# A change to a kernel

A Trainium2 kernel in raw Bass for eight cores. Each change is traced through the code before it is run; then its result is given, and at the end why.

## The inputs

From the reference program:

~~~python
kernel_name = 'mk_macaron_d1_jaxref_1024_d0da2c'
~~~

The reference program's inputs, by name, type and shape, before any split over the cores:

~~~text
L0_attn_hidden_states: float32 [8, 4096, 1024]
L0_attn_w_q: float32 [1024, 1024]
L0_attn_w_k: float32 [1024, 1024]
L0_attn_w_v: float32 [1024, 1024]
L0_attn_w_o: float32 [1024, 1024]
L0_attn_gate: float32 [1]
L0_attn_memory: float32 [1024, 1024]
L0_attn_memory_norm: float32 [1024]
L0_ffn_cn_w1: float32 [1024, 1024]
L0_ffn_cn_b1: float32 [1024]
L0_ffn_cn_w2: float32 [1024, 512]
L0_ffn_cn_b2: float32 [512]
L0_ffn_cn_w3: float32 [512, 256]
L0_ffn_cn_b3: float32 [256]
L0_ffn_cn_w4: float32 [256, 1]
L0_ffn_cn_b4: float32 [1]
L0_ffn_gc_w1: float32 [1024, 512]
L0_ffn_gc_b1: float32 [512]
L0_ffn_gc_w2: float32 [512, 256]
L0_ffn_gc_b2: float32 [256]
L0_ffn_gc_w3: float32 [256, 1]
L0_ffn_gc_b3: float32 [1]
L0_ffn_adaptive_range: float32 [1]
~~~

## The kernel

This version passes the check below. Parts that the changes do not touch are left out, as marked.

~~~python
import numpy as np
from contextlib import ExitStack
import concourse.bass as bass
import concourse.mybir as mybir
from concourse.bass_utils import run_bass_kernel_spmd
F32 = mybir.dt.float32
BF16 = mybir.dt.bfloat16
AF = mybir.ActivationFunctionType
ALU = mybir.AluOpType
AX = mybir.AxisListType
D = 1024
SEQ = 4096
DT = 8
T = 512
NB = SEQ // T
NTT = 4
LN_EPS = 1e-5
EPS = 1e-6
P_B1, P_B2, P_B3, P_GB1, P_GB2, P_MN, P_W4, P_GW3 = 0, 8, 12, 14, 18, 20, 28, 30
# ... lines 20 to 23 left out
NG = 24
# ... lines 25 to 33 left out
def qk_key(n):
    return "QK", QK_ORDER[n // 16][n % 16 // 8], n // 16, n % 8
# ... lines 36 to 41 left out
class Signal:
# ... lines 43 to 47 left out
    def up(self, key, by=1):
        self.n += by
        self.counts[key] = self.n
        return self.sem, by
    def at(self, key):
        if self.final:
            return self.sem, self.counts[key]
        return self.sem, self.counts.get(key, 1)
    def now(self):
        return self.sem, self.n
class Banks:
# ... lines 59 to 62 left out
    def take(self, key):
        self.slots[key] = (self.n % 8, self.n // 8)
        self.n += 1
        return self.slots[key]
    def at(self, key):
        if self.final:
            return self.slots[key]
        return self.slots.get(key, (0, 0))
# ... lines 71 to 74 left out
def emit(plan, final):
# ... lines 76 to 78 left out
    def din(name, shape):
        return nc.dram_tensor(name, shape, F32, kind="ExternalInput").ap()
# ... lines 81 to 90 left out
    gw2 = din("gw2", [512, 256])
    packed = din("packed", [128, P_N])
# ... lines 93 to 99 stand in the diff
    def sb(name, shape, dt, off=None):
        n = int(np.prod(shape[1:])) * (4 if dt == F32 else 2)
        if off is None:
            off = top[0]
            top[0] += -(-n // 32) * 32
        return nc.alloc_sbuf_tensor_at(name, shape, dt, offset=off), off
    w1, _ = sb("w1", [128, DT, D], BF16)
    w2, _ = sb("w2", [128, DT, 512], BF16)
    w3, _ = sb("w3", [128, 4, 256], BF16)
    w4r, _ = sb("w4r", [128, 2, 128], BF16)
    gw3r, _ = sb("gw3r", [128, 2, 128], BF16)
    wq_sb, xa = sb("wq_sb", [128, DT, D], BF16)
    wk_sb, _ = sb("wk_sb", [128, DT, D], BF16)
    wvo, _ = sb("wvo", [128, DT, D], BF16)
    wmo, xa3 = sb("wmo", [128, DT, D], BF16)
    spill, _ = sb("spill", [128, 2, DT, T], BF16, xa)
    x0_ring, _ = sb("x0_ring", [128, 8, D], F32, xa + 16384)
    wv_st, _ = sb("wv_st", [128, DT, D], BF16, xa)
    wo_st, _ = sb("wo_st", [128, DT, D], BF16, xa + 16384)
    mem_st, _ = sb("mem_st", [128, DT, D], BF16, xa)
    gw1a, _ = sb("gw1a", [128, DT, 512], BF16, xa3)
    gw2a, _ = sb("gw2a", [128, 4, 256], BF16, xa3 + 8192)
    gw1c, _ = sb("gw1c", [128, DT, 512], BF16, xa + 16384)
    gw2c, _ = sb("gw2c", [128, 4, 256], BF16, xa + 16384 + 8192)
    s_f, sf = sb("s_f", [128, DT, D], F32)
    s_bf, sbf = sb("s_bf", [128, DT, D], BF16)
    u_a, _ = sb("u_a", [128, 2, DT, T], BF16, sf)
    v_a, _ = sb("v_a", [128, 2, DT, T], BF16, sf + 16384)
    u_c, _ = sb("u_c", [128, 2, DT, T], BF16, sf)
    v_c, _ = sb("v_c", [128, 2, DT, T], BF16, sf + 16384)
    p1_a, _ = sb("p1_a", [128, DT, T], BF16, sbf)
    h1_a, _ = sb("h1_a", [128, DT, T], BF16, sbf + 8192)
    p1_c, _ = sb("p1_c", [128, DT, T], BF16, sbf)
    h1_c, _ = sb("h1_c", [128, DT, T], BF16, sbf + 8192)
    xt, _ = sb("xt", [128, 2, DT, T], BF16)
    xr, _ = sb("xr", [128, 4, D], F32)
    xtok, _ = sb("xtok", [128, NTT, D], BF16)
    r0 = top[0]
    top[0] += 40960
    ffn = {}
    for ph in "AC":
        ffn[ph] = dict(
            w1n=sb("w1n_" + ph, [128, 4, D], BF16, r0 if ph == "A" else xa)[0],
            h2=sb("h2_" + ph, [128, 4, T], BF16, r0 + 16384)[0],
            h3=sb("h3_" + ph, [128, 2, T], BF16, r0 + 20480)[0],
            ctr=sb("ctr_" + ph, [128, 12, 32], F32, r0 + 22528)[0],
            kt=sb("kt_" + ph, [128, 2, T], F32, r0 + 32768)[0],
            xs=sb("xs_" + ph, [128, 4, T], BF16, r0 + 36864)[0],
            cbf=sb("cbf_" + ph, [128, T], BF16, r0 + 30720)[0],
            th=sb("th_" + ph, [128, 3, T], F32, r0 + 24576)[0])
    tq_a, _ = sb("tq_a", [128, 2, D], F32, r0 + 8192)
    tq_7, _ = sb("tq_7", [128, NTT, D], F32, sf)
    tq_c, _ = sb("tq_c", [128, NTT, D], F32, xa + 32768)
    ffn["A"].update(u=u_a, v=v_a, p1=p1_a, h1=h1_a)
    ffn["C"].update(u=u_c, v=v_c, p1=p1_c, h1=h1_c)
# ... lines 155 to 167 stand in the diff
    onesz, _ = sb("onesz", [128, 128], BF16)
    pack, _ = sb("pack", [128, P_N], F32)
    ones32, _ = sb("ones32", [128, 128], F32, r0 + 24576)
    iota_a, _ = sb("iota_a", [128, 128], F32, r0 + 28672)
    iota_b, _ = sb("iota_b", [128, 128], F32, r0 + 29696)
    half, _ = sb("half", [128, 2], F32)
    misc, _ = sb("misc", [128, 16], F32)
# ... lines 175 to 179 left out
    bnq, _ = sb("bnq", [128, 2, NTT, 4, 6], F32)
    mv, _ = sb("mv", [128, 2, NTT, 2], F32)
    st_r, _ = sb("st_r", [128, 32], F32)
    st_nm, _ = sb("st_nm", [128, 32], F32)
    st_nmr, _ = sb("st_nmr", [128, 32], F32)
    st_hr, _ = sb("st_hr", [128, 32], F32)
    st_ir, _ = sb("st_ir", [128, 32], F32, r0 + 24064)
    st_q, _ = sb("st_q", [128, 32], F32, r0 + 24192)
    st_mup, _ = sb("st_mup", [128, 32], F32, r0 + 24320)
    tmp, _ = sb("tmp", [128, 12, 4], F32)
    qsum, _ = sb("qsum", [128, NTT, 4], F32)
    ck, _ = sb("ck", [128, 3, NTT], F32, r0 + 24448)
    tk, _ = sb("tk", [128, 2, 8, NTT], F32)
    rlm, _ = sb("rlm", [128, 2, 2, NTT], F32, r0 + 35840)
    macc, _ = sb("macc", [128, DT, NB], F32)
    msum, _ = sb("msum", [128, DT], F32, r0 + 31744)
    m_bf, _ = sb("m_bf", [128, DT], BF16, r0 + 31776)
    h1g, _ = sb("h1g", [128, 4], BF16, r0 + 31808)
    h2g, _ = sb("h2g", [128, 2], BF16, r0 + 31840)
    zacc, _ = sb("zacc", [128, DT], F32, r0 + 35904)
    zf, _ = sb("zf", [128, DT], F32, r0 + 35936)
    assert top[0] <= 229344, top[0]
    ps = nc.alloc_psum_tensor("ps", [128, 8, 512], F32)
    def sem(name):
        return st.enter_context(nc.semaphore(name))
    def sig(name):
        return Signal(sem(name), plan.setdefault(name, {}), final)
    bank_full = [sem(f"bank_full{i}") for i in range(8)]
    bank_free = [sem(f"bank_free{i}") for i in range(8)]
    banks = Banks(plan.setdefault("banks", {}), final)
    const_ld = sig("const_ld")
    x0_ld = [sig(f"x0_ld{i}") for i in range(8)]
    xr_ld = [sig(f"xr_ld{i}") for i in range(4)]
    xr_st = [sig(f"xr_st{i}") for i in range(4)]
# ... lines 214 to 220 stand in the diff
    wv_ld = sig("wv_ld")
    mem_ld = sig("mem_ld")
# ... lines 223 to 227 left out
    misc_ok = sig("misc_ok")
# ... lines 229 to 234 stand in the diff
    pre_ok = sig("pre_ok")
# ... lines 236 to 238 left out
    tok_ok = sig("tok_ok")
    x_ok = sig("x_ok")
    xs_ok = sig("xs_ok")
    tq_ok = sig("tq_ok")
    zinit_ok = sig("zinit_ok")
# ... lines 244 to 251 stand in the diff
    def spread_buffer(ph, b, tt):
# ... lines 253 to 261 left out
    def full_at(key):
        bk, use = banks.at(key)
        return bank_full[bk], use + 1
    def freed_at(key):
        bk, use = banks.at(key)
        return bank_free[bk], use + 1
    def tensor_program(te):
        def take(key):
            bk, use = banks.take(key)
            if use:
                te.wait_ge(bank_free[bk], use)
            return bk
        def transposes(ph, b):
            for bk2 in range(4):
                bk = take(("T", ph, b, bk2))
                dst = ps[:, bk, :].bitcast(BF16)
                for half_ in range(2):
                    dt = 2 * bk2 + half_
                    for tt in range(NTT):
                        if bk2 == 0 and half_ == 0:
                            te.wait_ge(*xn_ok.at((ph, b, tt)))
                        i = te.transpose(out=dst[:, half_ * T + tt * 128:half_ * T + tt * 128 + 128],
                                         in_=xtok[:, tt, dt * 128:(dt + 1) * 128],
                                         identity=idb[:, :])
                i.then_inc(bank_full[bk], 1)
# ... lines 287 to 339 left out
        def gnet(ph, layer):
            g1, g2 = (gw1a, gw2a) if ph == "A" else (gw1c, gw2c)
            bk = take(("G", ph, layer))
            if layer == 1:
                te.wait_ge(*gw_ld.at(ph))
                te.wait_ge(*msum_ok.at(ph))
                for et in range(4):
                    for dt in range(DT):
                        i = te.matmul(out=ps[:, bk, et:et + 1], lhsT=g1[:, dt, et * 128:(et + 1) * 128],
                                      rhs=m_bf[:, dt:dt + 1], start=(dt == 0), stop=(dt == DT - 1),
                                      skip_group_check=True)
            elif layer == 2:
                te.wait_ge(*freed_at(("G", ph, 1)))
                for et in range(2):
                    for kt in range(4):
                        i = te.matmul(out=ps[:, bk, et:et + 1], lhsT=g2[:, kt, et * 128:(et + 1) * 128],
                                      rhs=h1g[:, kt:kt + 1], start=(kt == 0), stop=(kt == 3),
                                      skip_group_check=True)
            else:
                te.wait_ge(*freed_at(("G", ph, 2)))
                for kt in range(2):
                    i = te.matmul(out=ps[:, bk, 0:1], lhsT=gw3r[:, kt, :], rhs=h2g[:, kt:kt + 1],
                                  start=(kt == 0), stop=(kt == 1), skip_group_check=True)
            i.then_inc(bank_full[bk], 1)
# ... lines 364 to 374 left out
        def value_group(b, g):
# ... lines 376 to 386 left out
            i.then_inc(bank_full[bk], 1)
        def qk_group(b, which, et):
            if b == 0 and et == 0:
                te.wait_ge(*wqk_ld["qk".index(which)].at("ld"))
            w_sb = wq_sb if which == "q" else wk_sb
            bk = take(("QK", which, b, et))
            for dt in range(DT):
# ... lines 394 to 408 stand in the diff
            for jt in range(NTT):
                bk = take(("A", b, jt))
                n = T - jt * 128
                for dt in range(DT):
                    i = te.matmul(out=ps[:, bk, 0:n], lhsT=sk[:, dt, jt * 128:(jt + 1) * 128],
                                  rhs=sq[:, dt, jt * 128:T], start=(dt == 0), stop=(dt == DT - 1))
                i.then_inc(bank_full[bk], 1)
# ... lines 416 to 429 stand in the diff
                te.wait_ge(*freed_at(("F", "m", 14)))
                te.wait_ge(*freed_at(("F", "m", 15)))
            if tt == 0 and eh == 0:
                te.wait_ge(*freed_at(("QK", "q", b, DT - 1)))
# ... lines 434 to 439 left out
        def local_out(b, tt, eh):
# ... lines 441 to 449 left out
            for jt in range(tt + 1):
                o = A_OFF[jt] + (tt - jt) * 128
                i = te.matmul(out=ps[:, bk, :], lhsT=a_t[:, o:o + 128],
                              rhs=v_sb[:, jt, eh * T:(eh + 1) * T],
                              start=(b == 0 and jt == 0), stop=(jt == tt))
            i.then_inc(bank_full[bk], 1)
# ... lines 456 to 462 stand in the diff
                              rhs=v_sb[:, jt, eh * T:(eh + 1) * T],
                              start=(jt == 0), stop=(jt == NTT - 1))
            i.then_inc(bank_full[bk], 1)
# ... lines 466 to 473 left out
                    fold_group("v" if b == 2 else "m", g)
# ... lines 475 to 490 stand in the diff
                  start=True, stop=True).then_inc(bank_full[bk], 1)
        for b in range(NB):
            transposes("P", b)
# ... lines 494 to 503 left out
        for layer in (1, 2, 3):
            gnet("A", layer)
        for b in range(NB):
            for k in range(3):
                if b > 0 or k > 0:
# ... lines 509 to 522 stand in the diff
            denominators(b)
# ... lines 524 to 528 left out
            if b < NB - 1:
                for g in range(16):
# ... lines 531 to 537 stand in the diff
    def scalar_program(s):
        def normalize(ph, b, tt):
# ... lines 540 to 549 stand in the diff
                src, scale, bias = x0_ring[:, i % 8, :], st_r[:, i:i + 1], st_nmr[:, i:i + 1]
            elif ph == "A":
                s.wait_ge(*x_ok.at((ph, i)))
# ... lines 553 to 577 stand in the diff
        def k_group(ph, b, g):
            et = g // 3
            if g % 3 != 0:
                return
            bk, use = banks.at(("UV", ph, b, g))
            if et >= 2:
                s.wait_ge(*freed_at(("UV", ph, b, g - 4)))
            elif b > 0:
                s.wait_ge(*freed_at(("UV", ph, b - 1, NG + g - 4)))
            s.wait_ge(bank_full[bk], use + 1)
            s.activation(out=ffn[ph]["kt"][:, et % 2, :], in_=ps[:, bk, :],
                         func=AF.Copy).then_inc(bank_free[bk], 1)
# ... lines 590 to 603 left out
        def gelu1(ph, b, k, p):
# ... lines 605 to 610 left out
            if p == 0 and ph == "C" and b == 0 and k == 0:
                s.wait_ge(*full_at(("PL", NB - 1, 3, 1)))
# ... lines 613 to 620 stand in the diff
                s.activation(out=ffn[ph]["h2"][:, et, :], in_=ps[:, bk, :], func=AF.Gelu,
                             bias=pack[:, P_B2 + et:P_B2 + et + 1]).then_inc(bank_free[bk], 1)
        def gelu3(ph, b, k):
            for et in range(2):
                bk, use = banks.at(("L3", ph, b, k, et))
                s.wait_ge(bank_full[bk], use + 1)
                s.activation(out=ffn[ph]["h3"][:, et, :], in_=ps[:, bk, :], func=AF.Gelu,
                             bias=pack[:, P_B3 + et:P_B3 + et + 1]).then_inc(bank_free[bk], 1)
# ... lines 629 to 635 left out
        def gnet(ph, layer):
            bk, use = banks.at(("G", ph, layer))
            s.wait_ge(bank_full[bk], use + 1)
            if layer == 1:
                for et in range(4):
                    i = s.activation(out=h1g[:, et:et + 1], in_=ps[:, bk, et:et + 1], func=AF.Gelu,
                                     bias=pack[:, P_GB1 + et:P_GB1 + et + 1])
            elif layer == 2:
                for et in range(2):
                    i = s.activation(out=h2g[:, et:et + 1], in_=ps[:, bk, et:et + 1], func=AF.Gelu,
                                     bias=pack[:, P_GB2 + et:P_GB2 + et + 1])
            else:
                i = s.activation(out=gtan[ph], in_=ps[:, bk, 0:1], func=AF.Tanh, scale=0.5,
                                 bias=gb3h)
            i.then_inc(bank_free[bk], 1)
        def fold_group(which, g):
# ... lines 652 to 655 left out
            dst = wvo if which == "v" else wmo
# ... lines 657 to 672 left out
        def cycle(ph, b, k):
# ... lines 674 to 683 left out
            if ph == "A" and b > 1 and k == 0:
# ... lines 685 to 692 stand in the diff
            gelu3(ph, b, k)
# ... lines 694 to 704 stand in the diff
                spread(ph, b - 1, 3)
                if ph == "A":
                    normalize("A", b - 1, 2)
        def elu(b, which, et):
            n = qk_index(which, b, et)
# ... lines 710 to 726 stand in the diff
            s.activation(out=s_bf[:, dt, eh * T:(eh + 1) * T], in_=s_f[:, dt, eh * T:(eh + 1) * T],
                         func=AF.Copy).then_inc(*sbf_ok.up((b, g)))
        nc.scalar.preload_act_table_set("gelu_and_others")
        s.wait_ge(*const_ld.at("pack"))
        s.activation(out=tg, in_=pack[:, P_GATE:P_GATE + 1], func=AF.Tanh,
                     scale=0.5).then_inc(*gate_ok.up("gate"))
# ... lines 733 to 756 left out
        normalize("A", NB - 2, 3)
# ... lines 758 to 764 stand in the diff
                for et in range(DT):
                    elu(b, which, et)
                if b == 0 and which == "k":
                    for tt in range(NTT):
# ... lines 769 to 784 stand in the diff
            for k in range(3):
                cycle("C", b, k)
        for tt in range(NTT):
            spread("C", NB - 1, tt)
    def vector_program(v):
        def step(i):
            i.then_inc(*dve_seq.up(dve_seq.n))
            v.wait_ge(*dve_seq.now())
        def statistics(ph, b, tt):
            if tt == 0 and b >= 2:
                v.wait_ge(*stat2_ok.at((ph, b - 2)))
            elif tt == 0 and ph == "B":
                v.wait_ge(*stat2_ok.at(("P", NB - 2 + b)))
            if ph == "P":
                v.wait_ge(*x0_ld[(4 * b + tt) % 8].at(4 * b + tt))
                src = x0_ring[:, (4 * b + tt) % 8, :]
            else:
                v.wait_ge(*freed_at(("PL", b, tt, 1)))
                src = xr[:, tt, :]
            for q in range(4):
                i = v.bn_stats(out=bnq[:, b % 2, tt, q, :], in_=src[:, q * 256:(q + 1) * 256])
            step(i)
            v.bn_aggr(out=mv[:, b % 2, tt, :],
                      in_=bnq[:, b % 2, tt, :, :]).then_inc(*bn_ok.up((ph, b, tt)))
# ... lines 809 to 826 stand in the diff
                i.then_inc(bank_free[bk], 1)
        def uv_group(ph, b, g):
# ... lines 829 to 834 left out
            v.wait_ge(bank_full[bk], use + 1)
# ... lines 836 to 840 left out
            else:
                v.tensor_tensor(out=ffn[ph]["v"][:, b % 2, et, :], in0=ps[:, bk, :],
                                in1=ffn[ph]["kt"][:, et % 2, :],
                                op=ALU.add).then_inc(bank_free[bk], 1)
        def feature_sums(ph, b):
            if ph == "A" and b < 2:
                v.wait_ge(*freed_at(("T", "P", b, 1)))
                v.wait_ge(*freed_at(("T", "P", b, 3)))
            else:
                v.wait_ge(*xt_ld[b % 2].at((ph, b)))
            if b > 0:
                v.wait_ge(*full_at(("UV", ph, b - 1, NG - 3)))
            elif ph == "C":
                v.wait_ge(*full_at(("D", NB - 1)))
            x, xs = xt[:, b % 2], ffn[ph]["xs"]
            v.tensor_tensor(out=xs[:, 0:2, :], in0=x[:, 0:2, :], in1=x[:, 4:6, :], op=ALU.add)
            v.tensor_tensor(out=xs[:, 2:4, :], in0=x[:, 6:8, :], in1=x[:, 2:4, :],
                            op=ALU.add).then_inc(*xs_ok.up((ph, b)))
        def prepare_w1(ph):
# ... lines 860 to 862 left out
            else:
                v.wait_ge(*freed_at(("QK", "q", NB - 1, DT - 1)))
# ... lines 865 to 869 left out
            if ph == "A":
                step(i)
                v.tensor_tensor(out=w1[:, 4:6, :], in0=w1[:, 4:6, :], in1=w1[:, 0:2, :],
                                op=ALU.subtract)
# ... lines 874 to 882 stand in the diff
        def coupling_offset(ph):
            v.wait_ge(*freed_at(("G", ph, 3)))
            v.tensor_scalar(out=c0[ph], in0=gtan[ph], scalar1=ar7, scalar2=0.1, op0=ALU.mult,
                            op1=ALU.add).then_inc(*c0_ok.up(ph))
            v.wait_ge(*c0_ok.at(ph))
        def token_couplings(ph, b):
            v.wait_ge(*freed_at(("L4", ph, b, 2)))
            if b > 0:
                v.wait_ge(*tok_ok.at((ph, b - 1)))
# ... lines 892 to 936 left out
        def fold_group(which, g):
# ... lines 938 to 941 left out
            dst = wvo if which == "v" else wmo
# ... lines 943 to 968 left out
        def elu(b, which, et):
# ... lines 970 to 974 left out
            if which == "q":
                v.scalar_tensor_tensor(out=sq[:, et, :], in0=ps[:, bk, :], scalar=1.0,
                                       in1=ebuf[:, n % 2, :], op0=ALU.add,
# ... lines 978 to 1002 stand in the diff
                v.wait_ge(bank_full[bk], use + 1)
                v.tensor_tensor(out=a_t[:, A_OFF[jt]:A_OFF[jt] + n], in0=ps[:, bk, 0:n],
                                in1=mask[:, 0:n], op=ALU.mult).then_inc(bank_free[bk], 1)
            if b == 0:
                for tt in range(NTT):
# ... lines 1008 to 1022 stand in the diff
            step(v.tensor_scalar(out=rlm[:, 0, 1, :], in0=rlm[:, 1, 1, :], scalar1=gact,
# ... lines 1024 to 1026 left out
            if b < NB - 1:
                if b == 0:
# ... lines 1029 to 1037 stand in the diff
                    x = xr[:, tt, eh * T:(eh + 1) * T]
                    bk, use = banks.at(("PM", b, tt, eh))
                    v.wait_ge(bank_full[bk], use + 1)
                    v.scalar_tensor_tensor(out=x, in0=ps[:, bk, :], scalar=rlm[:, 0, 1, tt:tt + 1],
                                           in1=x, op0=ALU.mult, op1=ALU.add).then_inc(bank_free[bk], 1)
                    v.wait_ge(bank_free[bk], use + 1)
                    bk, use = banks.at(("PL", b, tt, eh))
                    v.wait_ge(bank_full[bk], use + 1)
# ... lines 1046 to 1082 left out
        bk, use = banks.at(("ACTIVE",))
# ... lines 1084 to 1111 left out
                    cycle("A", b, k)
        token_couplings("A", NB - 1)
# ... lines 1114 to 1131 stand in the diff
            combine("C", NB - 1, tt)
    def gpsimd_program(g):
        def step(i):
            i.then_inc(*pool_seq.up(pool_seq.n))
            g.wait_ge(*pool_seq.now())
        def tt_(o, a, b, op):
            step(g.tensor_tensor(out=o, in0=a, in1=b, op=op))
        def ts_(o, a, s1, s2, op0, op1=None):
            if op1 is None:
                step(g.tensor_scalar(out=o, in0=a, scalar1=s1, scalar2=None, op0=op0))
            else:
                step(g.tensor_scalar(out=o, in0=a, scalar1=s1, scalar2=s2, op0=op0, op1=op1))
        def statistics(ph, b):
            c = slice(4 * b, 4 * b + 4)
            mean, var = mv[:, b % 2, :, 0], mv[:, b % 2, :, 1]
            t0, t1, t2 = tmp[:, 0, :], tmp[:, 1, :], tmp[:, 2, :]
            g.wait_ge(*bn_ok.at((ph, b, NTT - 1)))
            ts_(t0, var, LN_EPS, None, ALU.add)
            tt_(st_r[:, c], t0, half[:, 0:1].broadcast_to([128, 4]), ALU.pow)
            ts_(st_nm[:, c], mean, -1.0, None, ALU.mult)
# ... lines 1152 to 1170 stand in the diff
            t = [tmp[:, i, :] for i in range(12)]
            g.wait_ge(*ctr_ok.at((ph, b)))
            g.wait_ge(*c0_ok.at(ph))
            if b > 1:
                g.wait_ge(*x_ok.at((ph, 4 * (b - 2) + 3)))
                if ph == "A":
                    g.wait_ge(*xn_ok.at((ph, b - 2, 3)))
# ... lines 1178 to 1210 left out
            g.tensor_scalar(out=o[7], in0=o[0], scalar1=1.0, scalar2=None,
                            op0=ALU.mult).then_inc(*tok_ok.up((ph, b)))
        def store_tile(ph, b, tt):
            dst = {"A": x1_d, "B": x2_d, "C": out}[ph]
            i = 4 * b + tt
# ... lines 1216 to 1232 stand in the diff
                            in_=src[t * 128:(t + 1) * 128, :]).then_inc(*signal.up(key, 16))
        g.iota(iota_a[:, :], [[1, 128]], channel_multiplier=0,
# ... lines 1235 to 1240 left out
        g.memset(qsum[:, :, :], 0.0).then_inc(*iota_ok.up("iota"))
# ... lines 1242 to 1245 left out
        statistics("P", 1)
        load(gw1a, gw1, DT, gw_ld, "A", 512)
        load(gw2a, gw2, 4, gw_ld, "A", 256)
# ... lines 1249 to 1256 stand in the diff
        g.wait_ge(*spill_st[1].at(NB - 1))
        load(wv_st, wv, DT, wv_ld, "ld", D)
        for b in range(1, NB + 1):
# ... lines 1260 to 1265 stand in the diff
                load(mem_st, memT, DT, mem_ld, "ld", D)
            if b == 5:
# ... lines 1268 to 1270 left out
            if b == 6:
# ... lines 1272 to 1288 stand in the diff
                store_tile("C", b - 1, 3)
            for tt in range(3 if b < NB - 1 else NTT):
                store_tile("C", b, tt)
        for tt in range(NTT):
            g.wait_ge(*xr_st[tt].at(xr_item("C", 4 * (NB - 1) + tt)))
    def sync_program(q):
# ... lines 1295 to 1306 left out
        def load_xt(ph, b):
            src = {"A": xn1_d, "B": xn2_d, "C": xn3_d}[ph]
            n = xt_item(ph, b) - 2
            if n < NB:
                q.wait_ge(*freed_at(("UV", "A", n, NG - 1)))
            elif n < 2 * NB:
                q.wait_ge(*freed_at(("QK", QK_ORDER[n - NB][1], n - NB, DT - 1)))
            else:
# ... lines 1315 to 1327 stand in the diff
                q.wait_ge(*xn_ok.at(("P", (i - 8) // 4, i % 4)))
            q.dma_start(out=x0_ring[:, i % 8, :],
                        in_=hs[i * 128:(i + 1) * 128, :]).then_inc(*x0_ld[i % 8].up(i, 16))
        load_tiles("A", 0)
        load_xt("A", 2)
        load_xt("A", 3)
        for b in range(1, NB):
            if b + 3 < NB:
                load_xt("A", b + 3)
            elif b < NB - 1:
                load_xt("B", b + 3 - NB)
# ... lines 1339 to 1344 stand in the diff
                load_xt("C", b + 2 - NB)
        load_tiles("C", 0)
# ... lines 1347 to 1350 left out
            load_tiles("C", b)
# ... lines 1352 to 1397 left out
~~~

## The check

Each version is built for the chip and then run in the instruction-level simulator with its race detector on. The run must end, and the outputs must be finite and agree with the reference within bounds. A version can fail by a data race, a semaphore race, a deadlock, NaN or inf, wrong values, a read of memory that it has not written, or a refusal by the build. The simulator fills memory that was never written with NaN and refuses most reads of bytes that still belong to an earlier tile. The race detector takes semaphore waits and drains, with what follows from them, as order. Queue order serves between TensorE's matmuls and transposes, except in the row-tile case below; on another engine it does not order a compute instruction's write after an earlier compute instruction's read, whatever the distance. It also counts as data races, when nothing orders them, two engines on one PSUM bank and 32-partition quadrant, reads included; two matmuls from different row tiles of one tiling mode into one bank and quadrant; and two Pool instructions in which different Q7 cores both read or both write the same 16 partitions, the cores being counted from each operand's start partition. A wait on an engine's compute instruction covers its earlier compute instructions. Most reads of SBUF or PSUM bytes last written under another tensor's name are refused, padding included.

## Change 1, to the kernel above

~~~diff
--- before.py
+++ after.py
@@ -93,7 +93,8 @@
     out = nc.dram_tensor("out", [SEQ, D], F32, kind="ExternalOutput").ap()
     xn1_d = nc.dram_tensor("xn1_d", [NB, 128, DT, T], BF16, kind="Internal").ap()
     xn2_d = nc.dram_tensor("xn2_d", [NB, T, D], BF16, kind="Internal").ap()
-    xn3_d = nc.dram_tensor("xn3_d", [NB, 128, DT, T], BF16, kind="Internal").ap()
+    xn3_d = nc.dram_tensor("xn3_d", [NB, T, D], BF16, kind="Internal").ap()
+    sk_d = nc.dram_tensor("sk_d", [NB - 1, D, T], BF16, kind="Internal").ap()
     x1_d = nc.dram_tensor("x1_d", [SEQ, D], F32, kind="Internal").ap()
     x2_d = nc.dram_tensor("x2_d", [SEQ, D], F32, kind="Internal").ap()
     top = [1152]
@@ -155,13 +156,10 @@
     v_sb, _ = sb("v_sb", [128, NTT, D], BF16, r0)
     skt, _ = sb("skt", [128, NTT, D], BF16, r0 + 8192)
     sk, _ = sb("sk", [128, DT, T], BF16, r0 + 16384)
-    stage3, _ = sb("stage3", [128, DT, T], BF16, r0 + 16384)
     sq, _ = sb("sq", [128, DT, T], BF16, r0 + 24576)
     a_t, _ = sb("a_t", [128, 1280], BF16, r0 + 32768)
     ebuf, _ = sb("ebuf", [128, 2, T], BF16, r0 + 36864)
-    den_sb, _ = sb("den_sb", [128, T], F32, r0 + 36864)
-    zmn, _ = sb("zmn", [128, DT, 128], BF16, r0 + 38912)
-    dtr, _ = sb("dtr", [128, NTT, 32], F32, r0 + 35328)
+    zmn, _ = sb("zmn", [128, DT, 2], BF16, r0 + 38912)
     A_OFF = [0, 512, 896, 1152]
     idb, _ = sb("idb", [128, 128], BF16)
     mask, _ = sb("mask", [128, T], BF16)
@@ -214,7 +212,9 @@
     xt_ld = [sig(f"xt_ld{i}") for i in range(2)]
     spill_st = [sig(f"spill_st{i}") for i in range(2)]
     xn2_st = [sig(f"xn2_st{i}") for i in range(4)]
-    xn_st = sig("xn_st")
+    xn3_st = [sig(f"xn3_st{i}") for i in range(4)]
+    sk_st = sig("sk_st")
+    skt_ld = sig("skt_ld")
     w1_ld = sig("w1_ld")
     w2_ld = sig("w2_ld")
     gw_ld = sig("gw_ld")
@@ -229,6 +229,7 @@
     bn_ok = sig("bn_ok")
     stat_ok = sig("stat_ok")
     stat2_ok = sig("stat2_ok")
+    nrm_ok = sig("nrm_ok")
     xn_ok = sig("xn_ok")
     w1n_ok = sig("w1n_ok")
     mul_ok = sig("mul_ok")
@@ -244,8 +245,6 @@
     msum_ok = sig("msum_ok")
     c0_ok = sig("c0_ok")
     e_ok = sig("e_ok")
-    den_ok = sig("den_ok")
-    dtr_ok = sig("dtr_ok")
     rlm_ok = sig("rlm_ok")
     zmn_ok = sig("zmn_ok")
     sbf_ok = sig("sbf_ok")
@@ -394,15 +393,16 @@
                 i = te.matmul(out=ps[:, bk, :], lhsT=w_sb[:, dt, et * 128:(et + 1) * 128],
                               rhs=xt[:, b % 2, dt, :], start=(dt == 0), stop=(dt == DT - 1))
             i.then_inc(bank_full[bk], 1)
-        def sk_transposes(b):
-            te.wait_ge(*freed_at(("QK", "k", b, DT - 1)))
-            for tt in range(NTT):
-                bk = take(("ST", b, tt))
-                dst = ps[:, bk, :].bitcast(BF16)
-                for dt in range(DT):
-                    i = te.transpose(out=dst[:, dt * 128:(dt + 1) * 128],
-                                     in_=sk[:, dt, tt * 128:(tt + 1) * 128], identity=idb[:, :])
-                i.then_inc(bank_full[bk], 1)
+        def token_sums(b):
+            bk = take(("M", b))
+            for dt in range(DT):
+                for tt in range(NTT):
+                    if dt == 0:
+                        te.wait_ge(*xn_ok.at(("B", b, tt)))
+                    i = te.matmul(out=ps[:, bk, dt:dt + 1], lhsT=xtok[:, tt, dt * 128:(dt + 1) * 128],
+                                  rhs=onesz[:, 0:1], start=(tt == 0), stop=(tt == NTT - 1),
+                                  skip_group_check=True)
+            i.then_inc(bank_full[bk], 1)
         def scores(b):
             te.wait_ge(*freed_at(("QK", "q", b, DT - 1)))
             te.wait_ge(*freed_at(("QK", "k", b, DT - 1)))
@@ -416,14 +416,16 @@
         def denominators(b):
             bk = take(("D", b))
             te.wait_ge(*zmn_ok.at(b))
-            for dt in range(DT):
-                te.matmul(out=ps[:, bk, :], lhsT=zmn[:, dt, :], rhs=sq[:, dt, :],
-                          start=(dt == 0), stop=False)
-            for jt in range(NTT):
-                te.wait_ge(*freed_at(("A", b, jt)))
-                n = T - jt * 128
-                i = te.matmul(out=ps[:, bk, jt * 128:T], lhsT=onesz[:, :],
-                              rhs=a_t[:, A_OFF[jt]:A_OFF[jt] + n], start=False, stop=(jt == NTT - 1))
+            for tt in range(NTT):
+                o = ps[:, bk, 2 * tt:2 * tt + 2]
+                for dt in range(DT):
+                    te.matmul(out=o, lhsT=sq[:, dt, tt * 128:(tt + 1) * 128], rhs=zmn[:, dt, :],
+                              start=(dt == 0), stop=False, skip_group_check=True)
+                te.wait_ge(*freed_at(("A", b, tt)))
+                for jt in range(tt + 1):
+                    a = A_OFF[jt] + (tt - jt) * 128
+                    i = te.matmul(out=o, lhsT=a_t[:, a:a + 128], rhs=onesz[:, 0:2], start=False,
+                                  stop=(jt == tt), skip_group_check=True)
             i.then_inc(bank_full[bk], 1)
         def memory_out(b, tt, eh):
             if b == 0 and tt == 0 and eh == 0:
@@ -456,7 +458,7 @@
         def state_group(b, g):
             dt, eh = g // 2, g % 2
             if g == 0:
-                te.wait_ge(*freed_at(("ST", b, NTT - 1)))
+                te.wait_ge(*skt_ld.at(b))
             bk = take(("S", b, g))
             for jt in range(NTT):
                 i = te.matmul(out=ps[:, bk, :], lhsT=skt[:, jt, dt * 128:(dt + 1) * 128],
@@ -475,16 +477,10 @@
         def cycle(ph, b, k):
             layer2(ph, b, k)
             filler(ph, b, k, 0)
-            if ph == "C" and b == 0 and k == 0:
-                gnet("C", 1)
             layer3(ph, b, k)
             filler(ph, b, k, 1)
-            if ph == "C" and b == 0 and k == 0:
-                gnet("C", 2)
             layer4(ph, b, k)
             filler(ph, b, k, 2)
-            if ph == "C" and b == 0 and k == 0:
-                gnet("C", 3)
         bk = take(("ACTIVE",))
         te.wait_ge(*misc_ok.at("mn"))
         te.matmul(out=ps[:, bk, 0:1], lhsT=ones32[:, :], rhs=mnp,
@@ -509,14 +505,12 @@
                     cycle("A", b, k)
         for b in range(NB):
             if b > 0:
-                transposes("B", b - 1)
+                token_sums(b - 1)
                 for g in range(8):
                     value_group(b, g)
             for which in QK_ORDER[b]:
                 for et in range(DT):
                     qk_group(b, which, et)
-            if b < NB - 1:
-                sk_transposes(b)
             scores(b)
             memory_out(b, 0, 0)
             memory_out(b, 0, 1)
@@ -531,7 +525,10 @@
                     state_group(b, g)
         for g in range(NG):
             uv_group("C", 0, g)
-        transposes("B", NB - 1)
+            if g == 11:
+                token_sums(NB - 1)
+            if g in (13, 16, 19):
+                gnet("C", (13, 16, 19).index(g) + 1)
         for b in range(NB):
             for k in range(3):
                 cycle("C", b, k)
@@ -540,10 +537,12 @@
             i = 4 * b + tt
             if ph == "A" and b > 0:
                 s.wait_ge(*xn2_st[tt].at(b - 1))
-            elif ph == "B" and b == 0:
-                s.wait_ge(*xn2_st[tt].at(NB - 1))
+            elif ph == "B":
+                s.wait_ge(*(xn3_st[tt].at(b - 1) if b > 0 else xn2_st[tt].at(NB - 1)))
+                if b > 0 and tt == 0:
+                    s.wait_ge(*full_at(("M", b - 1)))
             elif tt == 0 and (ph, b) != ("P", 0):
-                s.wait_ge(*full_at(("T", ph, b - 1, 3) if b > 0 else ("T", "P", NB - 1, 3)))
+                s.wait_ge(*full_at(("T", "P", b - 1 if ph == "P" else NB - 1, 3)))
             if ph == "P":
                 s.wait_ge(*x0_ld[i % 8].at(i))
                 s.wait_ge(*stat_ok.at((ph, b)))
@@ -553,25 +552,20 @@
                 src, scale, bias = (xr[:, tt, :], tk[:, b % 2, 5, tt:tt + 1],
                                     tk[:, b % 2, 6, tt:tt + 1])
             else:
-                s.wait_ge(*stat_ok.at((ph, b)))
+                s.wait_ge(*nrm_ok.at((b, tt)))
                 src, scale, bias = xr[:, tt, :], st_r[:, i:i + 1], st_nmr[:, i:i + 1]
             s.activation(out=xtok[:, tt, :], in_=src, func=AF.Identity, scale=scale,
                          bias=bias).then_inc(*xn_ok.up((ph, b, tt)))
         def transposed(ph, b):
             if ph == "P" and b >= 4:
                 s.wait_ge(*spill_st[b % 2].at(b - 2))
-            if ph == "B" and b > 0:
-                s.wait_ge(*xn_st.at((ph, b - 1)))
             for bk2 in range(2):
                 bk, use = banks.at(("T", ph, b, bk2))
                 src = ps[:, bk, :].bitcast(BF16)
                 s.wait_ge(bank_full[bk], use + 1)
                 for half_ in range(2):
                     dt = 2 * bk2 + half_
-                    if ph == "P":
-                        dst = xt[:, b, dt, :] if b < 2 else spill[:, b % 2, dt, :]
-                    else:
-                        dst = stage3[:, dt, :]
+                    dst = xt[:, b, dt, :] if b < 2 else spill[:, b % 2, dt, :]
                     i = s.activation(out=dst, in_=src[:, half_ * T:(half_ + 1) * T],
                                      func=AF.Copy, accum_out=macc[:, dt, b:b + 1])
                 i.then_inc(bank_free[bk], 1)
@@ -613,8 +607,6 @@
             s.activation(out=pair(ffn[ph]["h1"], p), in_=src,
                          func=AF.Gelu).then_inc(*h1_ok.up((ph, b, k, p)))
         def gelu2(ph, b, k):
-            if ph == "C" and b == 0 and k == 0:
-                s.wait_ge(*xn_st.at(("B", NB - 1)))
             for et in range(4):
                 bk, use = banks.at(("L2", ph, b, k, et))
                 s.wait_ge(bank_full[bk], use + 1)
@@ -685,8 +677,6 @@
                 normalize("A", b - 2, 3)
             gelu2(ph, b, k)
             filler(ph, b, k, 0)
-            if ph == "C" and b == 0 and k == 0:
-                gnet("C", 1)
             if k == 2 and b + 1 < NB:
                 for p in range(3):
                     gelu1(ph, b + 1, 0, p)
@@ -694,11 +684,7 @@
             filler(ph, b, k, 1)
             if k == 2 and b + 1 < NB:
                 gelu1(ph, b + 1, 0, 3)
-            if ph == "C" and b == 0 and k == 0:
-                gnet("C", 2)
             tanh4(ph, b, k)
-            if ph == "C" and b == 0 and k == 0:
-                gnet("C", 3)
             if b > 0 and k < 2:
                 spread(ph, b - 1, 2 * k)
             if b > 0 and k == 2:
@@ -710,17 +696,9 @@
             bk, use = banks.at(("QK", which, b, et))
             if n >= 2:
                 s.wait_ge(*freed_at(qk_key(n - 2)))
-            if b > 0 and n % 16 == 0:
-                s.wait_ge(*dtr_ok.at(b - 1))
             s.wait_ge(bank_full[bk], use + 1)
             s.activation(out=ebuf[:, n % 2, :], in_=ps[:, bk, :],
                          func=AF.Exp).then_inc(*e_ok.up(n))
-        def denominators(b):
-            bk, use = banks.at(("D", b))
-            s.wait_ge(bank_full[bk], use + 1)
-            s.wait_ge(*freed_at(qk_key(16 * b + 15)))
-            s.activation(out=den_sb[:, :], in_=ps[:, bk, :],
-                         func=AF.Copy).then_inc(bank_free[bk], 1)
         def state_group(b, g):
             dt, eh = g // 2, g % 2
             s.wait_ge(*freed_at(("S", b, g)))
@@ -758,7 +736,6 @@
         nc.scalar.preload_act_table_set("exp_and_others")
         for b in range(NB):
             if b > 0:
-                transposed("B", b - 1)
                 for g in range(8):
                     value_group(b, g)
             for which in QK_ORDER[b]:
@@ -769,16 +746,19 @@
                         spread("A", NB - 1, tt)
                     for tt in range(NTT):
                         normalize("A", NB - 1, tt)
-            denominators(b)
             for tt in range(NTT):
+                if b == NB - 1 and tt == NTT - 1:
+                    k_group("C", 0, 0)
+                    k_group("C", 0, 3)
                 normalize("B", b, tt)
             if b < NB - 1:
                 for g in range(16):
                     state_group(b, g)
         nc.scalar.preload_act_table_set("gelu_and_others")
-        for g in range(NG):
+        for g in range(6, NG):
             k_group("C", 0, g)
-        transposed("B", NB - 1)
+            if g in (13, 16, 19):
+                gnet("C", (13, 16, 19).index(g) + 1)
         for p in range(4):
             gelu1("C", 0, 0, p)
         for b in range(NB):
@@ -809,18 +789,13 @@
         def transposed(ph, b):
             if ph == "P" and b >= 4:
                 v.wait_ge(*spill_st[b % 2].at(b - 2))
-            if ph == "B" and b > 0:
-                v.wait_ge(*xn_st.at((ph, b - 1)))
             for bk2 in range(2, 4):
                 bk, use = banks.at(("T", ph, b, bk2))
                 src = ps[:, bk, :].bitcast(BF16)
                 v.wait_ge(bank_full[bk], use + 1)
                 for half_ in range(2):
                     dt = 2 * bk2 + half_
-                    if ph == "P":
-                        dst = xt[:, b, dt, :] if b < 2 else spill[:, b % 2, dt, :]
-                    else:
-                        dst = stage3[:, dt, :]
+                    dst = xt[:, b, dt, :] if b < 2 else spill[:, b % 2, dt, :]
                     i = v.tensor_scalar(out=dst, in0=src[:, half_ * T:(half_ + 1) * T],
                                         scalar1=1.0, scalar2=0.0, op0=ALU.mult, op1=ALU.add,
                                         accum_out=macc[:, dt, b:b + 1])
@@ -874,9 +849,16 @@
                 i = v.tensor_tensor(out=w1[:, 2:4, :], in0=w1[:, 2:4, :], in1=w1[:, 6:8, :],
                                     op=ALU.subtract)
             i.then_inc(*w1n_ok.up(ph))
+        def token_sums(b):
+            bk, use = banks.at(("M", b))
+            v.wait_ge(bank_full[bk], use + 1)
+            v.tensor_copy(out=macc[:, :, b], in_=ps[:, bk, 0:DT]).then_inc(bank_free[bk], 1)
         def mean_of_tokens(ph):
-            v.wait_ge(*freed_at(("T", "P" if ph == "A" else "B", NB - 1, 1)))
-            v.wait_ge(*freed_at(("T", "P" if ph == "A" else "B", NB - 1, 3)))
+            if ph == "A":
+                v.wait_ge(*freed_at(("T", "P", NB - 1, 1)))
+                v.wait_ge(*freed_at(("T", "P", NB - 1, 3)))
+            else:
+                v.wait_ge(*freed_at(("M", NB - 1)))
             step(v.tensor_reduce(out=msum[:, :], in_=macc[:, :, :], axis=AX.X, op=ALU.add))
             v.tensor_scalar(out=m_bf[:, :], in0=msum[:, :], scalar1=1.0 / SEQ, scalar2=None,
                             op0=ALU.mult).then_inc(*msum_ok.up(ph))
@@ -978,25 +960,18 @@
                                        op1=ALU.max).then_inc(bank_free[bk], 1)
             else:
                 if et == 0:
-                    v.wait_ge(*(xn_st.at(("B", b - 1)) if b else tok_ok.at(("A", NB - 1))))
+                    v.wait_ge(*(sk_st.at(b - 1) if b else tok_ok.at(("A", NB - 1))))
                 v.scalar_tensor_tensor(out=sk[:, et, :], in0=ps[:, bk, :], scalar=1.0,
                                        in1=ebuf[:, n % 2, :], op0=ALU.add, op1=ALU.max,
                                        accum_out=zacc[:, et:et + 1]).then_inc(bank_free[bk], 1)
         def attention(b):
             if b == 0:
                 step(v.memset(zmn[:, :, :], 0.0))
-                v.tensor_copy(out=zmn[:, :, 1:128:32],
-                              in_=pack[:, P_MN:P_MN + DT].unsqueeze(2).broadcast_to([128, DT, 4])
-                              ).then_inc(*zmn_ok.up(0))
+                v.tensor_copy(out=zmn[:, :, 1],
+                              in_=pack[:, P_MN:P_MN + DT]).then_inc(*zmn_ok.up(0))
             for which in QK_ORDER[b]:
                 for et in range(DT):
                     elu(b, which, et)
-            if b < NB - 1:
-                for tt in range(NTT):
-                    bk, use = banks.at(("ST", b, tt))
-                    v.wait_ge(bank_full[bk], use + 1)
-                    v.tensor_copy(out=skt[:, tt, :],
-                                  in_=ps[:, bk, :].bitcast(BF16)).then_inc(bank_free[bk], 1)
             for jt in range(NTT):
                 bk, use = banks.at(("A", b, jt))
                 n = T - jt * 128
@@ -1008,15 +983,12 @@
                     combine("A", NB - 1, tt)
             if b == NB - 1:
                 prepare_w1("C")
-            v.wait_ge(*freed_at(("D", b)))
-            for q in range(4):
-                i = v.transpose(out=dtr[32 * q:32 * q + 32, :, :],
-                                in_=den_sb[32 * q:32 * q + 32, :].rearrange(
-                                    "p (a t) -> p a t", t=128)[:, :, 32 * q:32 * q + 32])
-            i.then_inc(*dtr_ok.up(b))
-            v.wait_ge(*dtr_ok.at(b))
-            step(v.tensor_scalar(out=rlm[:, 0, :, :], in0=dtr[:, :, 0:2].rearrange("p t c -> p c t"),
-                                 scalar1=EPS, scalar2=None, op0=ALU.max))
+            bk, use = banks.at(("D", b))
+            v.wait_ge(bank_full[bk], use + 1)
+            v.tensor_scalar(out=rlm[:, 0, :, :],
+                            in0=ps[:, bk, 0:2 * NTT].rearrange("p (t c) -> p c t", c=2),
+                            scalar1=EPS, scalar2=None, op0=ALU.max).then_inc(bank_free[bk], 1)
+            v.wait_ge(bank_free[bk], use + 1)
             step(v.reciprocal(out=rlm[:, 1, :, :], in_=rlm[:, 0, :, :]))
             v.tensor_scalar(out=rlm[:, 0, 0, :], in0=rlm[:, 1, 0, :], scalar1=omg,
                             scalar2=None, op0=ALU.mult)
@@ -1029,9 +1001,7 @@
                     step(v.tensor_copy(out=zf[:, :], in_=zacc[:, :]))
                 else:
                     step(v.tensor_tensor(out=zf[:, :], in0=zf[:, :], in1=zacc[:, :], op=ALU.add))
-                v.tensor_copy(out=zmn[:, :, 0:128:32],
-                              in_=zf[:, :].unsqueeze(2).broadcast_to([128, DT, 4])
-                              ).then_inc(*zmn_ok.up(b + 1))
+                v.tensor_copy(out=zmn[:, :, 0], in_=zf[:, :]).then_inc(*zmn_ok.up(b + 1))
             for tt in range(NTT):
                 v.wait_ge(*xr_ld[tt].at(xr_item("B", 4 * b + tt)))
                 for eh in range(2):
@@ -1114,18 +1084,18 @@
         combine("A", NB - 2, 3)
         for b in range(NB):
             if b > 0:
-                transposed("B", b - 1)
+                token_sums(b - 1)
             attention(b)
         for g in range(NG):
             uv_group("C", 0, g)
+            if g == 11:
+                token_sums(NB - 1)
+                mean_of_tokens("C")
         feature_sums("C", 1)
-        transposed("B", NB - 1)
-        mean_of_tokens("C")
+        coupling_offset("C")
         for b in range(NB):
             for k in range(3):
                 cycle("C", b, k)
-                if b == 0 and k == 0:
-                    coupling_offset("C")
         token_couplings("C", NB - 1)
         combine("C", NB - 2, 3)
         for tt in range(NTT):
@@ -1152,19 +1122,31 @@
             g.tensor_tensor(out=st_nmr[:, c], in0=st_nm[:, c], in1=st_r[:, c],
                             op=ALU.mult).then_inc(*stat_ok.up((ph, b)))
             ts_(st_hr[:, c], st_r[:, c], 0.5, None, ALU.mult)
-            if ph == "P":
-                tt_(st_ir[:, c], t0, half[:, 1:2].broadcast_to([128, 4]), ALU.pow)
-                tt_(t1, var, st_r[:, c], ALU.mult)
-                tt_(st_q[:, c], t1, st_r[:, c], ALU.mult)
-                tt_(qsum[:, :, :], bnq[:, b % 2, :, :, 1], bnq[:, b % 2, :, :, 4], ALU.add)
-                tt_(t0, qsum[:, :, 2], qsum[:, :, 3], ALU.subtract)
-                tt_(t1, qsum[:, :, 1], qsum[:, :, 0], ALU.subtract)
-                tt_(t2, t0, t1, ALU.add)
-                tt_(t0, t2, st_hr[:, c], ALU.mult)
-                ts_(st_mup[:, c], t0, 0.25, None, ALU.mult)
+            tt_(st_ir[:, c], t0, half[:, 1:2].broadcast_to([128, 4]), ALU.pow)
+            tt_(t1, var, st_r[:, c], ALU.mult)
+            tt_(st_q[:, c], t1, st_r[:, c], ALU.mult)
+            tt_(qsum[:, :, :], bnq[:, b % 2, :, :, 1], bnq[:, b % 2, :, :, 4], ALU.add)
+            tt_(t0, qsum[:, :, 2], qsum[:, :, 3], ALU.subtract)
+            tt_(t1, qsum[:, :, 1], qsum[:, :, 0], ALU.subtract)
+            tt_(t2, t0, t1, ALU.add)
+            tt_(t0, t2, st_hr[:, c], ALU.mult)
+            ts_(st_mup[:, c], t0, 0.25, None, ALU.mult)
             g.wait_ge(*stat_ok.at((ph, b)))
             g.tensor_scalar(out=tmp[:, 3, :], in0=st_hr[:, c], scalar1=1.0, scalar2=None,
                             op0=ALU.mult).then_inc(*stat2_ok.up((ph, b)))
+        def tile_statistics(b, tt):
+            n = 4 * b + tt
+            mean, var = mv[:, b % 2, tt, 0:1], mv[:, b % 2, tt, 1:2]
+            g.wait_ge(*bn_ok.at(("B", b, tt)))
+            ts_(tmp[:, 0, 0:1], var, LN_EPS, None, ALU.add)
+            tt_(st_r[:, n:n + 1], tmp[:, 0, 0:1], half[:, 0:1], ALU.pow)
+            ts_(st_nm[:, n:n + 1], mean, -1.0, None, ALU.mult)
+            g.tensor_tensor(out=st_nmr[:, n:n + 1], in0=st_nm[:, n:n + 1], in1=st_r[:, n:n + 1],
+                            op=ALU.mult).then_inc(*nrm_ok.up((b, tt)))
+            i = g.tensor_scalar(out=st_hr[:, n:n + 1], in0=st_r[:, n:n + 1], scalar1=0.5,
+                                scalar2=None, op0=ALU.mult)
+            if tt == NTT - 1:
+                i.then_inc(*stat2_ok.up(("B", b)))
         def couplings(ph, b):
             c = slice(4 * b, 4 * b + 4)
             o = [tk[:, b % 2, i, :] for i in range(8)]
@@ -1216,17 +1198,15 @@
             g.wait_ge(*(freed_at(("PL", b, tt, 1)) if ph == "B" else x_ok.at((ph, i))))
             g.dma_start(out=dst[i * 128:(i + 1) * 128, :],
                         in_=xr[:, tt, :]).then_inc(*xr_st[tt].up(xr_item(ph, i), 16))
-            if ph == "A":
-                g.wait_ge(*xn_ok.at((ph, b, tt)))
-                g.dma_start(out=xn2_d[b, tt * 128:(tt + 1) * 128, :],
-                            in_=xtok[:, tt, :]).then_inc(*xn2_st[tt].up(b, 16))
-        def store_xn(ph, b):
-            g.wait_ge(*freed_at(("T", ph, b, 1)))
-            g.wait_ge(*freed_at(("T", ph, b, 3)))
-            if ph == "P":
-                g.dma_start(out=xn1_d[b], in_=spill[:, b % 2]).then_inc(*spill_st[b % 2].up(b, 16))
-            else:
-                g.dma_start(out=xn3_d[b], in_=stage3[:, :, :]).then_inc(*xn_st.up((ph, b), 16))
+        def store_normalized(ph, b, tt):
+            dst, signal = (xn2_d, xn2_st[tt]) if ph == "A" else (xn3_d, xn3_st[tt])
+            g.wait_ge(*xn_ok.at((ph, b, tt)))
+            g.dma_start(out=dst[b, tt * 128:(tt + 1) * 128, :],
+                        in_=xtok[:, tt, :]).then_inc(*signal.up(b, 16))
+        def store_xn(b):
+            g.wait_ge(*freed_at(("T", "P", b, 1)))
+            g.wait_ge(*freed_at(("T", "P", b, 3)))
+            g.dma_start(out=xn1_d[b], in_=spill[:, b % 2]).then_inc(*spill_st[b % 2].up(b, 16))
         def load(dst, src, n, signal, key, width):
             for t in range(n):
                 g.dma_start(out=dst[:, t, 0:width],
@@ -1249,8 +1229,8 @@
         for b in range(2, NB):
             statistics("P", b)
             if b > 2:
-                store_xn("P", b - 1)
-        store_xn("P", NB - 1)
+                store_xn(b - 1)
+        store_xn(NB - 1)
         g.wait_ge(*xn_ok.at(("P", NB - 1, NTT - 1)))
         load(wo_st, woT, DT, wv_ld, "ld", D)
         g.wait_ge(*spill_st[0].at(NB - 2))
@@ -1260,6 +1240,7 @@
             couplings("A", b - 1)
             if b > 1:
                 store_tile("A", b - 2, 3)
+                store_normalized("A", b - 2, 3)
             if b == 3:
                 g.wait_ge(*freed_at(("F", "v", 14)))
                 g.wait_ge(*freed_at(("F", "v", 15)))
@@ -1272,17 +1253,18 @@
                 load(wk_sb, wkT, DT, wqk_ld[1], "ld", D)
             for tt in range(3 if b < NB else NTT):
                 store_tile("A", b - 1, tt)
-        for b in range(NB):
-            if b > 0:
-                store_xn("B", b - 1)
+                store_normalized("A", b - 1, tt)
+        for b in range(NB):
             if b == NB - 1:
                 g.wait_ge(*freed_at(("QK", "k", NB - 1, DT - 1)))
                 load(gw1c, gw1, DT, gw_ld, "C", 512)
                 load(gw2c, gw2, 4, gw_ld, "C", 256)
             for tt in range(NTT):
+                tile_statistics(b, tt)
                 store_tile("B", b, tt)
-            statistics("B", b)
-        store_xn("B", NB - 1)
+                if tt > 0:
+                    store_normalized("B", b, tt - 1)
+            store_normalized("B", b, NTT - 1)
         for b in range(NB):
             couplings("C", b)
             if b > 0:
@@ -1315,13 +1297,22 @@
                 q.wait_ge(*freed_at(("UV", "C", n - 2 * NB, NG - 1)))
             if ph == "A":
                 q.wait_ge(*spill_st[b % 2].at(b))
-            elif ph == "B":
+            else:
                 for tt in range(NTT):
-                    q.wait_ge(*xn2_st[tt].at(b))
-            else:
-                q.wait_ge(*xn_st.at(("B", b)))
+                    q.wait_ge(*(xn2_st if ph == "B" else xn3_st)[tt].at(b))
             q.dma_start(out=xt[:, b % 2], in_=src[b],
-                        transpose=(ph == "B")).then_inc(*xt_ld[b % 2].up((ph, b), 16))
+                        transpose=(ph != "A")).then_inc(*xt_ld[b % 2].up((ph, b), 16))
+        def transpose_sk(b):
+            q.wait_ge(*freed_at(("QK", "k", b, DT - 1)))
+            q.dma_start(out=sk_d[b].rearrange("(a p) t -> p a t", p=128),
+                        in_=sk[:, :, :]).then_inc(*sk_st.up(b, 16))
+            q.wait_ge(*sk_st.at(b))
+            if b > 0:
+                q.wait_ge(*full_at(("S", b - 1, 15)))
+            else:
+                q.wait_ge(*x_ok.at(("A", 4 * NB - 5)))
+            q.dma_start(out=skt[:, :, :], in_=sk_d[b],
+                        transpose=True).then_inc(*skt_ld.up(b, 16))
         q.dma_start(out=pack[:, :], in_=packed).then_inc(*const_ld.up("pack", 16))
         for i in range(SEQ // 128):
             if i >= 8:
@@ -1339,6 +1330,8 @@
             load_tiles("A", b)
         for b in range(NB):
             load_tiles("B", b)
+            if b < NB - 1:
+                transpose_sk(b)
             if b + 2 < NB:
                 load_xt("B", b + 2)
             else:
~~~

### Trace

1. The diff, in order.
- DRAM: `xn3_d` becomes [NB, T, D]; `sk_d` [7, 1024, 512] is added.
- SBUF: `stage3`, `den_sb` and `dtr` go; `zmn` shrinks to [128, 8, 2] at r0+38912.
- Semaphores: `xn3_st[4]`, `sk_st`, `skt_ld` and `nrm_ok` come; `xn_st`, `den_ok` and `dtr_ok` go.
- TensorE: `sk_transposes` goes, `token_sums` (bank "M") comes, `denominators` writes 8 columns, `state_group` waits `skt_ld`, `gnet("C")` moves among the C UV groups.
- ScalarE: `normalize` waits change, B transposes and `denominators` go, `k_group("C", 0, 0)` and `(…, 3)` move before `normalize("B", 7, 3)`.
- VectorE: `token_sums`, a direct PSUM read of D, `coupling_offset` earlier.
- Pool: `tile_statistics` and `store_normalized`. SP: transposing loads for C, and `transpose_sk`.

2. Are the new denominators right? The old code put z in columns 0, 32, … of `zmn` and mn in 1, 33, …. The same 32-column layout makes `onesz[:, 0:2]` a one column and a zero column, provided that its left-out fill has that pattern. For tt=0 the output is columns 0:2, eight zmn matmuls and one a_t matmul; for tt=3, columns 6:8, eight plus four, with offsets 384, 768, 1024, 1152. Each `start=True` clears bits of the whole bank, as the Trainium skill's PSUM page says, but the earlier column pair has finished accumulating by then, and data is not cleared. `token_sums` is sequential in the same way. Both close.

3. Is `rlm` read correctly from PSUM? `ps[:, bk, 0:8]` viewed "p (t c) -> p c t" gives [128, 2, 4], matching `rlm[:, 0, :, :]`; VectorE has one PSUM input and writes SBUF. `v.wait_ge(bank_free[bk], use + 1)` precedes the reciprocal. `zmn[:, :, 0]` is rewritten after D(b) is full, so its TensorE readers are done. This closes.

4. Does the sk path order its accesses? `transpose_sk(b)` waits for the last k elu, writes `sk_d[b]`, waits `sk_st.at(b)`, then transposes [1024, 512] into skt [128, 4, 1024]. For b=0 skt covers r0+8192..16384, the bytes of `tq_a`; `x_ok.at(("A", 27))` covers the last tile using it if block 7 uses `tq_7`, whose selection is in `spread_buffer`, left out. For b=1 to 6, S(b-1, 15) full ends the old reads. `elu` waits `sk_st.at(b - 1)` before overwriting sk, and earlier score reads are covered by VectorE's own waits on A banks. All transposes issue from SP, one stream. Closes on the printed lines.

5. Does xtok stay ordered? For b=1, tile tt, `normalize` waits `xn3_st[tt].at(0)` and, at tt=0, M(0) full; the latter ends all matmul reads of all four tiles. For b=0 it waits `xn2_st[tt].at(7)`. The Pool stores wait `xn_ok`. Closed.

6. Is `tile_statistics` safe on Pool? It waits `bn_ok` for (b, tt), and the power, negation and product each follow a step. The unstepped product reads `st_nm` and `st_r`, while the next instruction writes `st_hr`; the bytes differ. `stat2_ok` at tt=3 follows the stepped reads of `mv`, so VectorE's reuse at b+2 is ordered. Closed.

7. Can the M and gnet placements hang? M(7) needs `xn_ok(B, 7, 3)`. ScalarE issues that after `k_group` 0 and 3, whose UV banks TensorE fills before g=11. VectorE drains UV 0 to 11 before waiting for M(7), then signals `msum_ok`, needed by the G layer at g=13. ScalarE serves G layers in the same places, 13, 16 and 19. No cycle appears.

8. What bytes does the moved `k_group` write? It writes `ffn["C"]["kt"][:, et % 2, :]`. `kt_C` is [128, 2, 512] F32 at r0+32768: kt[0] is r0+32768..34816 and kt[1] r0+34816..36864. `k_group("C", 0, 3)` has et=1, so it writes kt[1]. `rlm` lies at r0+35840, 64 bytes, inside kt[1]. `rlm[:, 0, 1, 3]` is at byte 35840+28, and the bytes for `rlm[:, 0, 0, :]` start at 35840.

9. Who still reads `rlm` then? VectorE's b=7 loop runs `scalar=rlm[:, 0, 1, tt:tt + 1]` on PM(7, tt, eh); the divided `rlm[:, 0, 0, :]` presumably serves PL, whose line is left out. The tt=3 PM reads alone suffice. Earlier, ScalarE waited for block-wide `stat_ok` of ("B", 7), hence all four `bn_ok`, before any C `k_group`. Now the preceding work is `normalize("B", 7, 2)`, which waits `nrm_ok.at((7, 2))`, reaching only `bn_ok(B, 7, 2)`. VectorE's tt=3 instructions come after that.

10. Does another wait close it? `k_group` with b=0, et=1 takes neither branch (`et >= 2`, `b > 0`) and waits only for its UV bank, UV 3. Banks rotate modulo 8, so UV 3's own take waits for the take eight earlier: the fifth from the end of the sequence before UV 0. No S groups exist for b=7, so that sequence ends in PM and PL uses. The final four takes are freed only before UV 4 to 7. If tt=3's four are last, no PM of tt=3 is covered; if memory tiles run one tile ahead (the interleave is left out), the ending is PM30, PL21, PM31, PL30, PL31, and UV 3 covers only PM30, leaving PM31's read open. Could `xs_ok("C", 0)` cover it? The placement of `feature_sums("C", 0)` is left out; its printed wait for D(7) would let it stand before the tt loop, where it covers none of these reads. TensorE finishing the local products covers `a_t` reads only, not VectorE's use of `rlm`.

11. So ScalarE's write of kt[1] and VectorE's tt=3 reads of `rlm` have no printed wait between them. kt[0] overlaps only `a_t` (r0+32768..35328), whose TensorE reads end before UV 0 in queue order; kt[1] overlaps its tail likewise safely.

12. The arithmetic, transposes and store chains trace through, so the forecast rests on the early `k_group("C", 0, 3)`: an unordered write over `rlm` in the last attention block. The race detector is expected to report it whatever the timing; the remaining doubt is the left-out placement of `feature_sums("C", 0)` and the TensorE UV waits.

Verdict before the run: it fails with a data race (chance of passing: 17 in 100).

### Result

The version failed with a data race.

~~~text
RaceCondition: Single-core race (core 0)
WRITE(kt_C_86) without proper synchronization with prior op READ(rlm_122) which is DVE instruction #1388, but this WRITE is only synchronized with DVE instructions through #1385.
Prior Instruction I-15961 : DVE TensorScalarPtr out=[dt.float32@xr_72_set+3584:[[4096, 128], [1, 512]]] in=[dt.float32@ps_set+512:[[4096, 128], [1, 512]], dt.float32@rlm_122_set+7:[[16, 128], [1, 1]], dt.float32@xr_72_set+3584:[[4096, 128], [1, 512]]] op0=AluOpType.mult reverse0=False op1=AluOpType.add reverse1=False apply_transpose=False is_tensor_scalar_addr=False is_scalar_tensor_tensor=True is_tensor_tensor_scan=False negate_second_output=False  update:S[bank_free1]++1
Current Instruction I-12280 : ACT Activation out=[dt.float32@kt_C_86_set+512:[[1024, 128], [1, 512]]] in=[dt.float32@ps_set+3072:[[4096, 128], [1, 512]], 0, 1, 0] func=ActivationFunctionType.Copy  update:S[bank_free6]++1
~~~

## Trying a fix

Steps 8 to 10 found this. Instruction #1388 reads `rlm_122` at +7, `rlm[:, 0, 1, 3]`, into `xr` at +3584, so it is PM(7, 3, 1) on bank 1. The ACT write at `kt_C_86` +512 is `kt[1]` from bank 6, UV 3. Its order reaches #1385 only.

~~~diff
--- before.py
+++ after.py
@@ -750,4 +750,5 @@
                 if b == NB - 1 and tt == NTT - 1:
                     k_group("C", 0, 0)
+                    s.wait_ge(*freed_at(("PL", NB - 1, NTT - 1, 1)))
                     k_group("C", 0, 3)
                 normalize("B", b, tt)
~~~

The free of PL(7, 3, 1) comes after all four PM and PL instructions of tile 3, so the write to `kt[1]` follows every read of `rlm`. Those instructions need no C `k_group`, so no cycle arises. The next increment of that bank's free count comes from a UV group whose take waits for the counted one, so no semaphore race arises. What remains is a second fault in left-out lines, such as the xr loads or the reuse of `skt`. Chance of passing: 80 in 100.

The patched version passed the check.

The run confirms that one wait orders the `kt[1]` write after VectorE's tile 3 reads; the patched version was not run on a chip. It cures the fault. The overlap of `k_group("C", 0, 3)` with PM and PL of tile 3 is given up, while both calls still precede `normalize("B", 7, 3)`. That the PL increment follows its own `rlm` read rests on a left-out line. No other printed place needs mending.

## Why change 1 failed

The rule comes from the message and the check: semaphore waits or drains, with what follows from them, must order a write after an earlier read of the same bytes on another engine.

In the kernel before the change, every `normalize("B", 7, …)` waited for `stat_ok` of block 7. That stood behind `bn_ok` of tile 3, which VectorE raises after its last use of `rlm`, and every C `k_group` came later in ScalarE's program.

A chip could be harmed: the Trainium skill's overview page calls unsynced access to the same memory a real hazard, and an early write would replace the scale of that accumulation.

The trace in hindsight. The forecast of a data race was right. Steps 8 and 9 decided it, by placing `rlm` inside `kt[1]` and finding that `nrm_ok` stops at tile 2.

One false step: step 7, "VectorE drains UV 0 to 11"; the printed `k_group` frees groups 0, 3, 6 and 9 on ScalarE, so VectorE can drain only the other eight. No cycle follows from this.

Step 10 rested on two guessed endings. The result fits the one with tile 3's four takes last: bank 6 for UV 3 puts UV 0 on bank 3, and PM(7, 3, 1) on bank 1 is the second-last take. The doubt about `xs_ok` is settled too: nothing covered #1388. Steps 2 and 4 leaned on the left-out `onesz` fill and `spread_buffer`; the pass of the patched version bears both out in the simulator.

To carry over. When a block-wide wait is split into per-tile waits and another engine's write is moved ahead of the last tile, list every buffer that shares bytes with that write's output, and check that the remaining waits still cover the last tile's reads of them.
